# A change to a kernel

A Trainium2 kernel in raw Bass. Each change is traced through the code before it is run; then its result is given, and at the end why.

## The inputs

The reference program's inputs, by name, type and shape:

~~~text
L0_attn_x: float32 [8, 512, 128]
L0_attn_wq: float32 [128, 128]
L0_attn_bq: float32 [128]
L0_attn_wk: float32 [128, 128]
L0_attn_bk: float32 [128]
L0_attn_wv: float32 [128, 128]
L0_attn_bv: float32 [128]
L0_attn_wc: float32 [128, 128]
L0_attn_bc: float32 [128]
L0_ffn_router_w: float32 [8, 128]
L0_ffn_router_b: float32 [8]
L0_ffn_experts_inter: float32 [7, 128, 512]
L0_ffn_experts_out: float32 [7, 512, 128]
L1_attn_Wq: float32 [128, 128]
L1_attn_bq: float32 [128]
L1_attn_Wk: float32 [128, 128]
L1_attn_bk: float32 [128]
L1_attn_Wv: float32 [128, 128]
L1_attn_bv: float32 [128]
L1_attn_Wo: float32 [128, 128]
L1_attn_bo: float32 [128]
L1_ffn_signatures_raw: float32 [64, 128]
L1_ffn_knot_values: float32 [8]
L1_ffn_temperature: float32 [1]
L1_ffn_compress_w1: float32 [128, 32]
L1_ffn_compress_b1: float32 [32]
L1_ffn_compress_w2: float32 [32, 2]
L1_ffn_compress_b2: float32 [2]
L1_ffn_spline_w1: float32 [64, 2, 16]
L1_ffn_spline_b1: float32 [64, 16]
L1_ffn_spline_w2: float32 [64, 16, 1]
L1_ffn_spline_b2: float32 [64, 1]
L1_ffn_directions: float32 [64, 128]
L1_ffn_norm_gamma: float32 [128]
L1_ffn_norm_beta: float32 [128]
L1_ffn_output_scale: float32 [1]
L2_attn_Wq: float32 [128, 1024]
L2_attn_Wk: float32 [128, 1024]
L2_attn_Wv: float32 [128, 1024]
L2_attn_Wo: float32 [1024, 128]
L2_attn_bo: float32 [128]
L2_ffn_W: float32 [32, 128, 128]
L2_ffn_b: float32 [32, 128]
L2_ffn_ids: int32 [8]
L2_ffn_weights: float32 [8]
L3_attn_Wq: float32 [128, 128]
L3_attn_bq: float32 [128]
L3_attn_Wk: float32 [128, 128]
L3_attn_bk: float32 [128]
L3_attn_Wv: float32 [128, 128]
L3_attn_bv: float32 [128]
L3_ffn_gate_w: float32 [8, 128]
L3_ffn_w_up: float32 [8, 128, 512]
L3_ffn_w_down: float32 [8, 512, 128]
~~~

## The kernel

This version passes the check below. Parts that the changes do not touch are left out, as marked.

~~~python
from collections import namedtuple
from contextlib import ExitStack
import numpy as np
import concourse.bass as bass
import concourse.mybir as mybir
F32 = mybir.dt.float32
BF16 = mybir.dt.bfloat16
I32 = mybir.dt.int32
ALU = mybir.AluOpType
ACT = mybir.ActivationFunctionType
AX = mybir.AxisListType
P = 128
D = 128
B, L = 8, 512
TB = L // P
# ... lines 16 to 45 left out
    made = namedtuple("Lasting", names)(*[ALL_SEMS.ctx.enter_context(nc.semaphore(n)) for n in names.split()])
# ... lines 47 to 49 left out
def clear(nc, s, last=False):
# ... lines 51 to 58 left out
class Norm:
    def __init__(self, nc, ctx, G, s, tag, psum=None, n=1, own_xb=True, whole=0):
        sb = lambda name, shape, dt=F32: ctx.enter_context(nc.sbuf_tensor(f"{tag}_{name}", shape, dt))
        self.nc, self.G, self.s = nc, G, s
# ... lines 63 to 70 left out
        self.xn = sb("xn", [P, self.tiles, D])
        self.xnT = sb("xnT", [P, n * L])
        self.psum = psum if psum is not None else [
            ctx.enter_context(nc.psum_tensor(f"{tag}_psT{i}", [P, L], F32))[:] for i in range(min(n, 2))]
# ... lines 75 to 94 left out
    def scale(self, dve, turn, src, dst, k=0):
# ... lines 96 to 123 left out
    sb = lambda n, shape, dt=F32: ctx.enter_context(nc.sbuf_tensor(n, shape, dt))
    G = Shared()
    G.x, G.minus_half = sb("x", [P, NT + TB, D]), sb("minus_half", [P, TB])
    G.ident, G.ident16 = sb("ident", [P, P]), sb("ident16", [P, P], BF16)
    G.WcT, G.bcomb = sb("WcT", [D, D]), sb("bcomb", [P, D])
    G.M, G.gateT = sb("M", [D, KINDS, D]), sb("gateT", [D, KINDS])
    G.route = sb("route", [D, KINDS + NCT + COMP_H])
    G.table = sb("table", [NCT, T_ALL])
    G.knots, G.inv_temp, G.out_scale = sb("knots", [P, KINDS]), sb("inv_temp", [P, 1]), sb("out_scale", [P, 1])
    G.cb1, G.cw2, G.cb2 = sb("cb1", [COMP_H, 1]), sb("cw2", [COMP_H, 2]), sb("cb2", [P, 2])
    G.half_gamma, G.half_beta, G.desc = sb("half_gamma", [P, D]), sb("half_beta", [P, D]), sb("desc", [P, KINDS])
# ... lines 135 to 239 left out
def adapters_ffn(nc, G, tag, load_ahead=None):
    with ExitStack() as ctx:
        sb = lambda n, shape, dt=F32: ctx.enter_context(nc.sbuf_tensor(f"{tag}_{n}", shape, dt))
        pb = lambda n: [ctx.enter_context(nc.psum_tensor(f"{tag}_ps_{n}{i}", [P, L], F32)) for i in range(3)]
        s = semaphores(nc, "v_chain p_chain var_ready rstd_ready minus_ready xn_ready x_shifted xnT_psum xnT_ready "
                           "y_ready x_added")
        turned, y = pb("xT"), pb("y")
        N = Norm(nc, ctx, G, s, tag, [], own_xb=False, whole=B)
        minus, xn, xnT = sb("minus", [P, NT]), sb("xn2", [P, 3, TB, D]), sb("xnT2", [D, 3, L])
# ... lines 249 to 257 left out
                def add_to_x(b):
                    dve.wait_ge(s.y_ready, b + 1)
                    dve.wait_ge(s.x_shifted, b + 1)
                    dve.tensor_tensor(G.x[:, tiles(b)], y[b % 3][:].rearrange("p (t d) -> p t d", d=D), G.x[:, tiles(b)],
                                      ALU.add).then_inc(s.x_added, 1)
# ... lines 263 to 358 left out
def linear_experts_products(nc, own, G, inp):
    up, down = inp["L3_ffn_w_upT"], inp["L3_ffn_w_down"]
    E, I = up.shape[0], up.shape[1]
# ... lines 362 to 397 left out
def linear_experts_ffn(nc, G, tag, out=None):
    E = KINDS
    HALVES = NT // WT
    HB = B // HALVES
    NY, NZ = 5, 3
    with ExitStack() as ctx:
        sb = lambda n, shape, dt=F32: ctx.enter_context(nc.sbuf_tensor(f"{tag}_{n}", shape, dt))
        pb = lambda n, shape: ctx.enter_context(nc.psum_tensor(f"{tag}_ps_{n}", shape, F32))
# ... lines 406 to 409 left out
        N = Norm(nc, ctx, G, s, tag, [], own_xb=False, whole=B)
        xT = sb("xT", [D, B, L])
        turned = [turned_ps[:], y[NY - 1][:].rearrange("p e d -> p (e d)")]
# ... lines 413 to 415 left out
        T = RankTiles(rest=sb("rest", [P, WT, KINDS])[:], top=sb("top", [P, WT])[:], desc=G.desc[:])
        half = lambda h: slice(h * WT, (h + 1) * WT)
# ... lines 418 to 559 left out
    sb = lambda n, shape, dt=F32: ctx.enter_context(nc.sbuf_tensor(n, shape, dt))
    G.routerT, G.router_b = sb("routerT", [D, KINDS]), sb("router_b", [P, KINDS])
    G.upto, G.ones = sb("upto", [P, P]), sb("ones", [P, P])
# ... lines 563 to 578 left out
    NP = 4
# ... lines 580 to 600 left out
def capacity_experts_ffn(nc, G, inp, tag, rest):
    E = KINDS - 1
    I = inp["L0_ffn_experts_inter"].shape[2]
    C = I // P
    Q = SLOT_TILES
    QUARTER = 1 << 5
    QUARTERS = CAP // QUARTER
    W = D + KINDS
    NX = 4
    with ExitStack() as ctx:
        sb = lambda n, shape, dt=F32: ctx.enter_context(nc.sbuf_tensor(f"{tag}_{n}", shape, dt))
        pb = lambda n, shape: ctx.enter_context(nc.psum_tensor(f"{tag}_ps_{n}", shape, F32))
# ... lines 613 to 628 left out
        rows, empty = sb("rows", [P, NT, W]), sb("empty", [P, Q, W])
        xn = rows[:, :, 0:D]
        N = Norm(nc, ctx, G, s, tag, [], own_xb=False, whole=B)
        minus, xnT = sb("minus", [P, NT]), sb("xnT2", [D, 2, L])
# ... lines 633 to 653 left out
        logits_ps, prefix, total = up[0], up[2], up[3]
        with nc.Block() as block:
# ... lines 656 to 753 left out
            def _(dve):
                do = Chain(dve, s.v_chain)
                te = lambda ap: ap[:, 0:NT * KINDS].rearrange("p (t e) -> p t e", e=KINDS)
                def choose():
# ... lines 758 to 768 left out
                    T = RankTiles(rest=second[:], top=top[:], desc=G.desc[:])
# ... lines 770 to 867 left out
            def _(act):
                def normalise(b):
                    act.wait_ge(s.minus_ready, b + 1)
                    for t in range(b * TB, (b + 1) * TB):
                        act.activation(xn[:, t, :], G.x[:, t, :], ACT.Identity, bias=minus[:, t:t + 1],
                                       scale=N.rstd[:, t:t + 1]).then_inc(s.xn_ready, 1)
# ... lines 874 to 962 left out
SB = 2
def segment_attention_prepare(nc, ctx, G, inp):
    sb = lambda n, shape, dt=F32: ctx.enter_context(nc.sbuf_tensor(n, shape, dt))
    G.seg_w = {n: sb(f"seg_{n}", [D, D]) for n in ("wq", "wk", "wv", "wc")}
    G.seg_bq, G.seg_bk = sb("seg_bq", [D, 1]), sb("seg_bk", [D, 1])
    G.seg_bv, G.seg_bc = sb("seg_bv", [D, 1]), sb("seg_bc", [P, D])
    G.seg_P = sb("seg_P", [P, SB, TB, P])
# ... lines 970 to 981 left out
def segment_attention(nc, G, tag, rest):
    SEG = 32
    NS = L // SEG
    ST = P // SEG
    SCALE = float(np.float32(1.0) / np.sqrt(np.float32(8)))
    with ExitStack() as ctx:
        sb = lambda n, shape, dt=F32: ctx.enter_context(nc.sbuf_tensor(f"{tag}_{n}", shape, dt))
        pb = lambda n: [ctx.enter_context(nc.psum_tensor(f"{tag}_ps_{n}{j}", [P, 512], F32)) for j in range(SB)]
# ... lines 990 to 993 left out
        q_ps, k_ps, v_ps, g_ps = pb("q"), pb("k"), pb("v"), pb("g")
        N = Norm(nc, ctx, G, s, tag, [], own_xb=False, whole=B)
        minus, xn, xnT = sb("minus", [P, NT]), sb("xn2", [P, SB, TB, D]), sb("xnT2", [D, SB, L])
# ... lines 997 to 999 left out
        pT = sb("pT", [P, SB, TB, SEG])
        sg, mg, rg = sb("sg", [NS, SB, NS]), sb("mg", [NS, SB]), sb("rg", [NS, SB])
        pgT, gT, fT = sb("pgT", [NS, SB, NS]), sb("gT", [D, SB, NS]), sb("fT", [D, SB, L])
        W = G.seg_w
        tiles = lambda j: slice(j * TB, (j + 1) * TB)
        by_tile = lambda ps: ps[:].rearrange("p (t d) -> p t d", d=D)
        with nc.Block() as block:
# ... lines 1007 to 1010 left out
            def _(pe):
# ... lines 1012 to 1035 left out
                def scores(j):
                    i = j % SB
                    pe.wait_ge(s.q_ready, j + 1)
                    pe.wait_ge(s.k_ready, j + 1)
                    for t in range(TB):
                        ts = slice(t * P, (t + 1) * P)
                        last = pe.matmul(k_ps[i][:, ts], qT[:, i, ts], kT[:, i, ts], start=True, stop=True)
                    last.then_inc(s.s_psum, 1)
                    pe.wait_ge(s.vg_ready, j + 1)
                    pe.matmul(g_ps[i][0:NS, 128:128 + NS], qT[:, i, 0:L:SEG], kT[:, i, 0:L:SEG], start=True, stop=True
                              ).then_inc(s.sg_psum, 1)
# ... lines 1047 to 1050 left out
                def products(j):
                    i = j % SB
                    pe.wait_ge(s.v_ready, j + 1)
                    stir(pe, G, q_ps[i][:], 2)
                    pe.wait_ge(s.p_ready, ST * (j + 1))
                    for t in range(TB):
                        last = pe.matmul(q_ps[i][:, t * P:(t + 1) * P], v[:, i, t, :], G.seg_P[:, i, t, :],
                                         start=True, stop=True)
                    last.then_inc(s.fused_psum, 1)
                    pe.wait_ge(s.pgT_ready, j + 1)
                    pe.matmul(g_ps[i][:, 384:384 + NS], vg[:, i], pgT[:, i], start=True, stop=True).then_inc(s.gout_psum, 1)
# ... lines 1062 to 1083 left out
            def _(dve):
# ... lines 1085 to 1089 left out
                def shift(j):
# ... lines 1091 to 1093 left out
                    for a in range(ST):
                        rows = slice(a * SEG, (a + 1) * SEG)
# ... lines 1096 to 1137 left out
                def add_to_x(j):
                    dve.wait_ge(s.out_psum, j + 1)
                    dve.wait_ge(s.x_shifted, j + 1)
                    dve.tensor_tensor(G.x[:, tiles(j)], by_tile(v_ps[j % SB]), G.x[:, tiles(j)], ALU.add).then_inc(s.x_added, 1)
# ... lines 1142 to 1159 left out
            def _(pool):
# ... lines 1161 to 1172 left out
                def place(j):
# ... lines 1174 to 1178 left out
                    for a in range(ST):
                        rows = slice(a * SEG, (a + 1) * SEG)
# ... lines 1181 to 1193 left out
            def _(act):
                def normalise(j):
# ... lines 1196 to 1198 left out
                    for t in range(TB):
                        n = j * TB + t
                        act.activation(xn[:, j % SB, t, :], G.x[:, n, :], ACT.Identity, bias=minus[:, n:n + 1],
                                       scale=N.rstd[:, n:n + 1]).then_inc(s.xn_ready, 1)
# ... lines 1203 to 1249 left out
def spline_prepare(nc, own, G, inp):
    s = semaphores(nc, "sp_loaded sp_chain desc_made")
    raw = own.enter_context(nc.sbuf_tensor("raw", [D, NCT], F32))
    q, neg, sm = (own.enter_context(nc.sbuf_tensor(n, [D, NCT], F32)) for n in ("sq", "sneg", "ssum"))
# ... lines 1254 to 1273 left out
    def signatures(dve):
# ... lines 1275 to 1283 left out
        acc = sm[:, 0:KINDS]
# ... lines 1285 to 1295 left out
def spline_ffn(nc, G, tag, rest=None, late=None):
    NR = KINDS + NCT
    HALVES = 2
    HT = NT // HALVES
    HB = B // HALVES
    ND, NZ = 3, 3
    with ExitStack() as ctx:
        sb = lambda n, shape, dt=F32: ctx.enter_context(nc.sbuf_tensor(f"{tag}_{n}", shape, dt))
        pb = lambda n, shape: ctx.enter_context(nc.psum_tensor(f"{tag}_ps_{n}", shape, F32))
# ... lines 1305 to 1308 left out
        N = Norm(nc, ctx, G, s, tag, [], own_xb=False, whole=B)
        SH = [P, NT, KINDS]
        minus, xn, xnT = sb("minus", [P, NT]), sb("xn", [P, NT, D]), sb("xnT", [D, B, L])
        route, rows = sb("route", [P, NT, NR]), sb("rows", [P, NT, T_DIR])
# ... lines 1313 to 1318 left out
        turned = [pb(f"turned{i}", [P, L]) for i in range(2)]
# ... lines 1320 to 1325 left out
        with nc.Block() as block:
# ... lines 1327 to 1533 left out
            def _(pe):
# ... lines 1535 to 1596 left out
                for h in range(HALVES):
                    first = h * HB
# ... lines 1599 to 1603 left out
                    spare = unused if h == 0 else comp_ps[:]
# ... lines 1605 to 1628 left out
def narrow_prepare(nc, ctx, G, inp, k):
    sb = lambda n, shape, dt=F32: ctx.enter_context(nc.sbuf_tensor(f"n{k}_{n}", shape, dt))
    R = f"L{k}_attn_"
    scale = float(np.float32(1.0) / np.sqrt(np.float32(W8)))
    G.nw = sb("w", [D, 3 * D])
    G.nb = sb("b", [P, 3 * D])
# ... lines 1635 to 1637 left out
        G.nwo, G.nbo = sb("wo", [D, D]), sb("bo", [P, D])
        G.rope = sb("rope", [P, 2, TB, 2, W8 // 2])
        loads += [(G.nwo[:], inp[R + "Wo"]), (G.nbo[:], row_layout(inp[R + "bo"])), *((G.rope[:, :, :, h], inp["rope"]) for h in range(2))]
    G.lanes = [sb(f"lanes{i}", [P, 2, H * TB, LANE], BF16) for i in range(2 if k == 1 else 1)]
    G.v_pad = [sb(f"v_pad{i}", [P, H * TB, 32]) for i in range(2)]
# ... lines 1643 to 1662 left out
def narrow_attention(nc, G, k, tag, own):
    once = k == 1
    made, loaded, load, scale_queries, clear_values, clear_lanes = own
    QH = 4
    LAG = 3 if once else 2
    PB = H // 2
    PAIRS = B * PB
    PU = 2 * TB
    UNITS = PAIRS * PU
    QUADS = PAIRS // 2
    NA, NK = (3, 3) if once else (4, 2)
    NS, NF, NR = 3, 3, 4
    FIRST = 2
    NP = 24 if once else 20
# ... lines 1677 to 1681 left out
    with ExitStack() as ctx:
        sb = lambda n, shape, dt=F32: ctx.enter_context(nc.sbuf_tensor(f"{tag}_{n}", shape, dt))
        pb = lambda n, shape, dt=F32: ctx.enter_context(nc.psum_tensor(f"{tag}_ps_{n}", shape, dt))
# ... lines 1685 to 1689 left out
        sa = [pb(f"a{i}", [P, 512]) for i in range(NA)]
        st = [pb(f"t{i}", [P, 512]) for i in range(NK)]
        o_ps, ot_ps = pb("o", [P, L]), pb("ot", [P, TB, P])
        ot_flat = ot_ps[:].rearrange("p t k -> p (t k)")
        early = [ot_flat, st[0][:], st[1][:], o_ps[:]]
        N = Norm(nc, ctx, G, s, tag, [ot_flat], own_xb=False)
# ... lines 1696 to 1698 left out
        pT = sb("pT", [P, NP, L])
        oT, ao, rs = sb("oT", [P, L]), sb("ao", [P, TB, H, W8]), sb("rs", [P, TB, QH])
        if once:
# ... lines 1702 to 1704 left out
            sr, t1 = sb("sr", [P, PU]), sb("t1", [P, TB, D])
            aoT, minus = sb("aoT", [D, L]), sb("minus", [P, TB])
        else:
            first, sum1, rec1 = sb("first", [P, NF, PU, L]), sb("sum1", [P, NR * PU]), sb("rec1", [P, NR * PU])
# ... lines 1709 to 1720 left out
        with nc.Block() as block:
            @block.sync
            def _(sp):
# ... lines 1724 to 1733 left out
                def part_of_lanes(j, pairs, done):
                    rows = slice(pairs.start * PU, pairs.stop * PU)
# ... lines 1736 to 1739 left out
                def turn_shifted(g):
                    j, pair = divmod(g, PB)
# ... lines 1742 to 1769 left out
            def _(pe):
# ... lines 1771 to 1789 left out
                def score(n):
                    g, t, a = n // PU, n % PU // 2, head_of(n)
                    j, pair = divmod(g, PB)
# ... lines 1793 to 1802 left out
                def scores(g, t):
                    if t == 0:
                        lanes_here(g)
                    n = PU * g + 2 * t
                    bank_free(n + 1)
                    score(n)
                    score(n + 1)
                def by_keys_and_score(p, i, a):
                    n = PU * p + 2 * i + a
                    j, pair = divmod(p, PB)
# ... lines 1813 to 1824 left out
                def by_keys(p, i, a):
                    n = PU * p + 2 * i + a
                    if n >= NK:
                        pe.wait_ge(s.probs_ready, n - NK + 1)
                    pe.wait_ge(s.normal_ready, NORMS_BY_DVE * (p + 1))
                    pe.wait_ge(s.rest_ready, p + 1)
                    for t in range(TB):
                        last = pe.transpose(st[n % NK][:, t * P:(t + 1) * P],
                                            first[:, p % NF, 2 * t + a, i * P:(i + 1) * P], G.ident[:])
                    last.then_inc(s.keys_psum, 1)
                def products(m):
                    q, kt = divmod(m, TB)
                    j = 2 * q // PB
                    if m == 0:
                        pe.wait_ge(made.v_cleared, 2)
                        pe.wait_ge(made.v_set, 2)
                    if q * 2 % PB == 0 and kt == 0:
                        pe.wait_ge(s.v_ready, j + 1)
                    pe.wait_ge(s.probs_ready, PU * (2 * q + 1) + 2 * kt + 2)
                    if q and kt == 0:
                        pe.wait_ge(s.sums_ready, q)
                    for c in range(QH):
                        g = 2 * q + c // 2
                        last = pe.matmul(o_ps[32 * c:32 * c + 32, :], G.v_pad[j % 2][:, (g % PB * TB + kt) * 2 + c % 2, :],
                                         pT[:, (PU * g + 2 * kt + c % 2) % NP, :], start=(kt == 0), stop=(kt == TB - 1))
                    last.then_inc(s.pv_done, 1)
# ... lines 1851 to 1916 left out
            def _(dve):
# ... lines 1918 to 1961 left out
                def maximum(n):
                    dve.wait_ge(s.score_psum, n + 1)
                    dve.tensor_reduce(neg_max[:, column(n):column(n) + 1], sa[n % NA][:], AX.X, ALU.max, negate=True
                                      ).then_inc(s.max_ready, 1)
                def invert_sums(g):
                    dve.wait_ge(s.first_ready, PU * (g + 1))
                    n = g % NR * PU
                    dve.reciprocal(rec1[:, n:n + PU], sum1[:, n:n + PU]).then_inc(s.inverse_ready, 1)
                    dve.wait_ge(s.inverse_ready, g + 1)
# ... lines 1971 to 1984 left out
                def add_to_x(j, step):
                    if once and step:
                        dve.wait_ge(s.biased, j + 1)
                        dve.wait_ge(s.proj_psum, j + 1)
                        dve.tensor_tensor(x_of(j), ot_ps[:], t1[:], ALU.add).then_inc(s.x_added, 1)
                    elif step:
                        dve.wait_ge(s.out_ready, QH * (j + 1))
                        dve.tensor_tensor(x_of(j), x_of(j), ao[:].rearrange("p t h w -> p t (h w)"), ALU.add
                                          ).then_inc(s.x_added, 1)
                        dve.wait_ge(s.x_added, j + 1)
# ... lines 1995 to 2019 left out
                for p in range(PAIRS):
                    j, r = divmod(p, PB)
                    for slot_no in range(PU):
# ... lines 2023 to 2025 left out
                        if not once and p + 1 < PAIRS:
# ... lines 2027 to 2032 left out
                        if j and at == (2, 4):
                            add_to_x(j - 1, 0)
                        if j and at == (2, 7):
                            add_to_x(j - 1, 1)
# ... lines 2037 to 2052 left out
                add_to_x(B - 1, 0)
                add_to_x(B - 1, 1)
            @block.gpsimd
            def _(pool):
# ... lines 2057 to 2077 left out
                def copy_v(j):
                    pool.wait_ge(s.qkv_added, TB * (j + 1))
                    if j >= 2:
                        pool.wait_ge(s.pv_done, TB * QH * (j - 1))
                    do(pool.tensor_copy(G.v_pad[j % 2][:, :, 0:W8], qkv[:, 2]))
                    pool.engine_nop().then_inc(s.v_ready, 1)
# ... lines 2084 to 2094 left out
                def add_out_bias(j):
                    if j:
                        pool.wait_ge(s.x_added, j)
                    do(pool.tensor_tensor(t1[:], x_of(j), G.nbo[:].unsqueeze(1).to_broadcast([P, TB, D]), ALU.add))
# ... lines 2099 to 2104 left out
                def shift(g):
                    j, pair = divmod(g, PB)
                    pool.wait_ge(s.max_ready, PU * (g + 1))
                    pool.wait_ge(s.lanes_first, 32 * (j + 1))
                    pool.wait_ge(s.lanes_turned, 32 * (j + 1))
                    part = lambda i: pair_rows(j, pair)[:, :, SHIFT + i]
# ... lines 2111 to 2116 left out
                def normalise_rest(g):
                    pool.wait_ge(s.inverse_ready, g + 1)
                    for u in range(NORMS_BY_DVE, PU):
                        n, f = g % NR * PU + u, first[:, g % NF, u, :]
# ... lines 2121 to 2124 left out
                if once:
                    negate_means(0)
                    pool.wait_ge(made.nw_loaded, loaded)
                    pool.wait_ge(made.lanes_set, 3 * len(G.lanes))
# ... lines 2129 to 2138 left out
                copy_v(0)
# ... lines 2140 to 2146 left out
                for p in range(PAIRS):
                    j, r = divmod(p, PB)
                    if once and p + LAG - 1 < PAIRS:
                        shift(p + LAG - 1)
                    if not once and p + 1 < PAIRS:
                        normalise_rest(p + 1)
                    if j + 1 < B:
# ... lines 2154 to 2159 left out
                        if r == 2:
                            copy_high(j + 1, 1)
                            copy_v(j + 1)
# ... lines 2163 to 2177 left out
            def _(act):
                def copy_xnT(j, of_ps):
# ... lines 2180 to 2182 left out
                    act.activation(N.xnT[:], of_ps, ACT.Copy).then_inc(s.xnT_ready, 1)
                def first_exp(n):
                    act.wait_ge(s.max_ready, n + 1)
                    g = n // PU
                    if g >= NF:
                        act.wait_ge(s.keys_psum, PU * (g - NF + 1))
                    act.activation(first[:, g % NF, n % PU, :], sa[n % NA][:], ACT.Exp, bias=neg_max[:, n:n + 1],
                                   accum_out=sum1[:, n % (NR * PU):n % (NR * PU) + 1]).then_inc(s.first_ready, 1)
                def probs(n):
                    act.wait_ge(s.keys_psum, n + 1)
                    if n >= NP:
                        g, u = divmod(n - NP, PU)
                        act.wait_ge(s.pv_done, TB * (g // 2) + u // 2 + 1)
                    act.activation(pT[:, n % NP, :], st[n % NK][:], ACT.Exp).then_inc(s.probs_ready, 1)
                def copy_sums(q):
                    act.wait_ge(s.pv_done, TB * (q + 1))
                    if q:
                        act.wait_ge(s.sumsT_psum, q)
                    act.activation(oT[:], o_ps[:], ACT.Copy).then_inc(s.sums_ready, 1)
                def copy_heads(j):
# ... lines 2203 to 2205 left out
                    act.activation(aoT[:], ot_flat, ACT.Copy).then_inc(s.aoT_ready, 1)
                def normalise(j, t):
# ... lines 2208 to 2210 left out
                    act.activation(N.xn[:, t, :], G.x[:, j * TB + t, :], ACT.Identity, bias=minus[:, t:t + 1],
                                   scale=N.rstd[:, t:t + 1]).then_inc(s.xn_ready, 1)
                def split_high(j):
# ... lines 2214 to 2219 left out
                    act.activation(slot(j, HI), qk, ACT.Copy).then_inc(s.hi_ready, 1)
# ... lines 2221 to 2224 left out
                copy_xnT(0, sa[0][:])
# ... lines 2226 to 2228 left out
                copy_xnT(1, sa[1][:])
# ... lines 2230 to 2234 left out
                for p in range(PAIRS):
                    j, r = divmod(p, PB)
                    for slot_no in range(PU):
# ... lines 2238 to 2240 left out
                        if not once and p + LAG < PAIRS:
# ... lines 2242 to 2255 left out
        clear(nc, s + made)
WH = 64
NS = 2
def wide_prepare(nc, ctx, G, inp, inbound):
    sb = lambda n, shape, dt=F32: ctx.enter_context(nc.sbuf_tensor(f"w_{n}", shape, dt))
    I = H * WH
    G.ww = {n: sb(n, [D, I]) for n in ("Wq", "Wk", "Wv")}
    G.wwo, G.wbo = sb("wo", [P, I // P, D]), sb("bo", [P, D])
    G.alibi = sb("alibi", [P, H, L])
# ... lines 2265 to 2267 left out
    def load(sp):
        for n, sem in zip(("Wq", "Wk", "Wv"), (inbound.wq_loaded, inbound.wk_loaded, inbound.wv_loaded)):
            sp.dma_start(G.ww[n][:], inp["L2_attn_" + n]).then_inc(sem, 16)
# ... lines 2271 to 2282 left out
        dve.wait_ge(s.alibi_ready, h + 1)
    return s, load, make_distance, make_alibi
def wide_attention(nc, G, tag, own):
    inbound, made, make_distance, make_alibi = own
    SCALE = float(WH) ** -0.5
    LAG = 2
    PB = H // 2
# ... lines 2290 to 2375 stand in the diff
                    j, pair = divmod(g, PB)
                    if j and pair == 0:
                        pe.wait_ge(s.out_ready, j)
                    pe.matmul(acc_ps[:], G.wwo[:, pair, :], pairT[:, g % 2, :], start=(pair == 0),
# ... lines 2380 to 2393 stand in the diff
                    if n >= len(spare):
                        pe.wait_ge(s.v_first, n - len(spare) + 1)
                    pe.matmul(spare[n % len(spare)][:], xnT[0][:, t * P:(t + 1) * P],
# ... lines 2397 to 2416 stand in the diff
                pe.wait_ge(s.xnT_ready, 1)
                pe.wait_ge(inbound.wq_loaded, 16)
                pe.wait_ge(inbound.wk_loaded, 16)
                for g in range(LAG + 1):
                    project_q(g)
                    project_k(g)
                    if g == 0:
                        pe.wait_ge(inbound.wv_loaded, 16)
                    for n in range(2 * TB):
                        if n // len(spare) == g:
                            first_v_product(n)
# ... lines 2428 to 2469 stand in the diff
            def _(dve):
                do = Chain(dve, s.v_chain)
                def copy_k(g):
# ... lines 2473 to 2497 stand in the diff
                        part = e[:, g % NF, 2 * t + a, 0:width(t)]
                        dve.tensor_scalar(part, part, rec[:, n:n + 1], None, ALU.mult).then_inc(s.normal_ready, 1)
                def copy_v(n):
                    dve.wait_ge(s.v_psum, n + 1)
# ... lines 2502 to 2508 stand in the diff
                        do.free(dve.bn_stats(N.stats[:, t, :], G.x[:, j * TB + t, :]))
                def normalise(j):
                    if j:
                        dve.wait_ge(s.xnT_psum, j)
                    dve.wait_ge(s.rstd_ready, j + 1)
                    for t in range(TB):
                        dve.tensor_scalar(N.xn[:, t, :], G.x[:, j * TB + t, :], N.mv[:, t, 0:1], N.rstd[:, t:t + 1],
                                          ALU.subtract, ALU.mult).then_inc(s.xn_ready, 1)
                def add_to_x(j):
                    x = x_of(j)
                    if j == 0:
# ... lines 2520 to 2526 stand in the diff
                N.aggregate(dve, do)
                normalise(0)
                statistics(1)
                N.aggregate(dve, do)
                for g in range(LAG + 1):
                    copy_k(g)
                    if g == 0:
                        normalise(1)
# ... lines 2535 to 2576 stand in the diff
                make_distance(pool)
                for j in range(B):
                    N.gpsimd(pool, j + 1)
                    pool.wait_ge(s.rstd_ready, j + 1)
            @block.scalar
            def _(act):
                def copy_q(g):
# ... lines 2584 to 2590 stand in the diff
                        act.wait_ge(s.max_ready, n + 1)
# ... lines 2592 to 2610 stand in the diff
                        act.wait_ge(s.outT_psum, j)
                    act.activation(outT[:], acc_ps[:], ACT.Copy).then_inc(s.out_ready, 1)
                def copy_xnT(j):
                    act.wait_ge(s.xnT_psum, j + 1)
                    if j >= 2:
                        act.wait_ge(s.k_psum, PB * (j - 1))
# ... lines 2617 to 2623 stand in the diff
                    act.activation(vw[0][:, t, half * 512:(half + 1) * 512], spare[n % len(spare)][:], ACT.Copy
                                   ).then_inc(s.v_first, 1)
                copy_xnT(0)
                copy_q(0)
# ... lines 2628 to 2665 stand in the diff
def program(nc, inp, out, stages=ALL):
    with ExitStack() as ctx:
        ALL_SEMS.ctx, ALL_SEMS.made, ALL_SEMS.free, ALL_SEMS.lasting = ctx, 0, [], ()
        inbound = lasting(nc, "wq_loaded wk_loaded wv_loaded wo_loaded")
        G = setup(nc, ctx, inp)
        wide, rest = None, None
        for n, stage in enumerate(stages):
# ... lines 2673 to 2704 left out
def layout(inputs):
    a = {k: np.ascontiguousarray(v) for k, v in inputs.items()}
    turned = {"L3_ffn_w_upT": a.pop("L3_ffn_w_up").transpose(0, 2, 1), "L3_ffn_gate_wT": a.pop("L3_ffn_gate_w").T}
    turned["L0_ffn_router_wT"] = a.pop("L0_ffn_router_w").T
    turned |= {f"L0_attn_{n}T": a.pop(f"L0_attn_{n}").T for n in ("wq", "wk", "wv", "wc")}
    turned["L1_ffn_signatures_rawT"] = a.pop("L1_ffn_signatures_raw").T
    turned |= {f"L3_attn_{n}T": a.pop(f"L3_attn_{n}").T for n in ("Wq", "Wk", "Wv")}
    a.update({k: np.ascontiguousarray(v) for k, v in turned.items()})
# ... lines 2713 to 2730 left out
~~~

## The check

Each version is built for the chip and then run in the instruction-level simulator with its race detector on. The run must end, and the outputs must be finite and agree with the reference within bounds. A version can fail by a data race, a semaphore race, a deadlock, NaN or inf, wrong values, a read of memory that it has not written, or a refusal by the build. The simulator fills memory that was never written with NaN and refuses most reads of bytes that still belong to an earlier tile.

## Change 1, to the kernel above

~~~diff
--- before.py
+++ after.py
@@ -2290,86 +2290,94 @@
     PAIRS = B * PB
     PU = 2 * TB
     UNITS = PAIRS * PU
-    NF, NP = 3, 8
+    NF = 3
+    TURNS = ((0,), (1,), (2, 3))
+    TU = 2 * len(TURNS)
     with ExitStack() as ctx:
         sb = lambda n, shape, dt=F32: ctx.enter_context(nc.sbuf_tensor(f"{tag}_{n}", shape, dt))
         pb = lambda n, shape, dt=F32: ctx.enter_context(nc.psum_tensor(f"{tag}_ps_{n}", shape, dt))
         s = semaphores(nc, "v_chain p_chain var_ready rstd_ready xn_ready xnT_psum xnT_ready v_psum v_copied q_psum "
                        "q_ready k_psum k_ready score_psum max_ready first_ready inverse_ready normal_ready keys_psum "
                        "probs_ready pv_done pair_ready acc_done out_ready outT_psum x_added v_first_psum v_first")
-        sa = [pb(f"a{i}", [P, 512]) for i in range(2)]
+        sa = [[pb(f"a{i}{k}", [P, 512]) for i in range(2)] for k in range(2)]
         st = [pb(f"t{i}", [P, 512]) for i in range(2)]
-        o_ps = [pb(f"o{i}", [P, 512]) for i in range(2)]
-        acc_ps, misc = pb("acc", [P, 512]), pb("misc", [P, 512])
-        N = Norm(nc, ctx, G, s, tag, [misc[:]], own_xb=False)
-        spare = [o_ps[0], o_ps[1], acc_ps, st[0], st[1]]
+        acc_ps, vo_ps = pb("acc", [P, 512]), pb("vo", [P, 512])
+        N = Norm(nc, ctx, G, s, tag, [vo_ps[:]], own_xb=False)
+        q_ps, k_ps = sa[0]
+        spare = [acc_ps, st[0], st[1], vo_ps]
         xnT = [N.xnT, sb("xnT1", [P, L])]
         vw = [sb(f"v{i}", [P, TB, H * WH]) for i in range(2)]
         q_side = [sb(f"q_side{i}", [P, L]) for i in range(NS)]
         k_side = [sb(f"k_side{i}", [P, L]) for i in range(NS)]
         neg_max, total, rec = sb("neg_max", [P, UNITS]), sb("total", [P, UNITS]), sb("rec", [P, UNITS])
-        e, pT = sb("e", [P, NF, PU, L]), sb("pT", [P, NP, L])
+        e, pT = sb("e", [P, NF, PU, L]), sb("pT", [P, TU, L])
         pairT, outT, t1 = sb("pairT", [P, 2, L]), sb("outT", [D, L]), sb("t1", [P, TB, D])
         x_of = lambda j: G.x[:, j * TB:(j + 1) * TB, :]
         width = lambda t: (t + 1) * P
+        def turned(kt, a):
+            m = min(kt, len(TURNS) - 1)
+            return 2 * m + a, sum(L - c * P for c in TURNS[m] if c < kt) if m == len(TURNS) - 1 else 0
+        def unit_width(m):
+            return sum(L - kt * P for kt in TURNS[m])
         with nc.Block() as block:
             @block.tensor
             def _(pe):
                 def project_q(g):
                     j, pair = divmod(g, PB)
-                    before = g - LAG - 2
-                    jp, r = divmod(before, PB)
                     if g:
-                        pe.wait_ge(s.k_ready, g)
-                    if before == -1:
-                        pe.wait_ge(s.xnT_ready, 2)
-                    if before >= 0:
-                        pe.wait_ge(s.v_copied, min(before + 1, 2 * TB * (B - 1)))
-                        if r == 1 and jp:
-                            pe.wait_ge(s.x_added, jp)
+                        pe.wait_ge(s.q_ready, g)
+                        pe.wait_ge(s.max_ready, PU * (g - 1 if g <= LAG else g - 2) + 6)
                     if j and pair == 0:
                         pe.wait_ge(s.xnT_ready, j + 1)
-                    pe.matmul(misc[:], G.ww["Wq"][:, pair * P:(pair + 1) * P], xnT[j % 2][:], start=True, stop=True
+                    pe.matmul(q_ps[:], G.ww["Wq"][:, pair * P:(pair + 1) * P], xnT[j % 2][:], start=True, stop=True
                               ).then_inc(s.q_psum, 1)
                 def project_k(g):
                     j, pair = divmod(g, PB)
-                    pe.wait_ge(s.q_ready, g + 1)
-                    pe.matmul(misc[:], G.ww["Wk"][:, pair * P:(pair + 1) * P], xnT[j % 2][:], start=True, stop=True
+                    if g:
+                        pe.wait_ge(s.k_ready, g)
+                    pe.matmul(k_ps[:], G.ww["Wk"][:, pair * P:(pair + 1) * P], xnT[j % 2][:], start=True, stop=True
                               ).then_inc(s.k_psum, 1)
                 def scores(g, t):
-                    pe.wait_ge(s.q_ready, g + 1)
-                    pe.wait_ge(s.k_ready, g + 1)
+                    n = PU * g + 2 * t
+                    if t == 0:
+                        made = min(g + 2, PAIRS) if g >= LAG else g + 1
+                        pe.wait_ge(s.q_ready, made)
+                        pe.wait_ge(s.k_ready, made)
+                    if n >= 4:
+                        pe.wait_ge(s.max_ready, n - 2)
                     for a in range(2):
-                        n = PU * g + 2 * t + a
-                        if n >= 2:
-                            pe.wait_ge(s.max_ready, n - 1)
                         rows = slice(a * WH, (a + 1) * WH)
-                        pe.matmul(sa[a][:, 0:width(t)], q_side[g % NS][rows, t * P:(t + 1) * P],
+                        pe.matmul(sa[t % 2][a][:, 0:width(t)], q_side[g % NS][rows, t * P:(t + 1) * P],
                                   k_side[g % NS][rows, 0:width(t)], start=True, stop=True
                                   ).then_inc(s.score_psum, 1)
-                def by_keys(g, kt):
-                    if kt == 0:
+                def by_keys(g, m):
+                    if m == 0:
                         pe.wait_ge(s.normal_ready, PU * (g + 1))
                     for a in range(2):
-                        n = PU * g + 2 * kt + a
+                        n = TU * g + 2 * m + a
                         if n >= 2:
                             pe.wait_ge(s.probs_ready, n - 1)
-                        for t in range(kt, TB):
-                            last = pe.transpose(st[a][:, t * P:(t + 1) * P], e[:, g % NF, 2 * t + a, kt * P:(kt + 1) * P],
-                                                G.ident[:])
+                        for kt in TURNS[m]:
+                            first = turned(kt, a)[1] - kt * P
+                            for t in range(kt, TB):
+                                last = pe.transpose(st[a][:, first + t * P:first + (t + 1) * P],
+                                                    e[:, g % NF, 2 * t + a, kt * P:(kt + 1) * P], G.ident[:])
                         last.then_inc(s.keys_psum, 1)
                 def products(g, kt):
                     j, pair = divmod(g, PB)
-                    pe.wait_ge(s.probs_ready, PU * g + 2 * kt + 2)
-                    if g >= 2 and kt == 0:
-                        pe.wait_ge(s.pair_ready, g - 1)
-                    if j and pair == 0 and kt == 0:
-                        pe.wait_ge(s.v_copied, 2 * TB * j)
+                    if kt == 0:
+                        if g:
+                            pe.wait_ge(s.pair_ready, g)
+                        pe.wait_ge(s.v_copied, min(g + 1, 2 * TB * (B - 1)))
+                        if j and pair >= 1:
+                            pe.wait_ge(s.x_added, j)
+                    pe.wait_ge(s.probs_ready, TU * g + 2 * min(kt, len(TURNS) - 1) + 2)
                     on = slice(kt * P, L)
                     for a in range(2):
+                        unit, first = turned(kt, a)
                         c = (2 * pair + a) * WH
-                        pe.matmul(o_ps[g % 2][a * WH:(a + 1) * WH, on], vw[j % 2][:, kt, c:c + WH],
-                                  pT[:, (PU * g + 2 * kt + a) % NP, on],
+                        pe.matmul(vo_ps[a * WH:(a + 1) * WH, on], vw[j % 2][:, kt, c:c + WH],
+                                  pT[:, unit, first:first + L - kt * P],
                                   start=(kt == 0), stop=(kt == TB - 1)).then_inc(s.pv_done, 1)
                 def output(g):
                     pe.wait_ge(s.pair_ready, g + 1)
@@ -2380,14 +2388,15 @@
                               stop=(pair == PB - 1)).then_inc(s.acc_done, 1)
                 def v_product(n):
                     j, r = divmod(n, PB)
-                    pe.wait_ge(s.k_ready, n + LAG + 2)
+                    if n:
+                        pe.wait_ge(s.pair_ready, n)
                     pe.wait_ge(s.xnT_ready, j + 2)
                     if r == 1 and j:
                         pe.wait_ge(s.x_added, j)
                     if r == 5 and j + 2 < B:
                         pe.wait_ge(s.xnT_ready, j + 3)
                     t, half = n % (2 * TB) // 2, n % 2
-                    pe.matmul(misc[:], xnT[(n // (2 * TB) + 1) % 2][:, t * P:(t + 1) * P],
+                    pe.matmul(vo_ps[:], xnT[(n // (2 * TB) + 1) % 2][:, t * P:(t + 1) * P],
                               G.ww["Wv"][:, half * 512:(half + 1) * 512], start=True, stop=True).then_inc(s.v_psum, 1)
                 def first_v_product(n):
                     t, half = divmod(n, 2)
@@ -2397,20 +2406,16 @@
                               G.ww["Wv"][:, half * 512:(half + 1) * 512], start=True, stop=True).then_inc(s.v_first_psum, 1)
                 def out_T(j):
                     pe.wait_ge(s.out_ready, j + 1)
-                    pe.wait_ge(s.k_ready, min(PAIRS, PB * (j + 1) + LAG + 3))
-                    if j:
-                        pe.wait_ge(s.x_added, j)
-                    for t in range(TB):
-                        last = pe.transpose(misc[:, t * P:(t + 1) * P], outT[:, t * P:(t + 1) * P], G.ident[:])
+                    pe.wait_ge(s.pair_ready, min(PAIRS, PB * (j + 1) + 1))
+                    for t in range(TB):
+                        last = pe.transpose(vo_ps[:, t * P:(t + 1) * P], outT[:, t * P:(t + 1) * P], G.ident[:])
                     last.then_inc(s.outT_psum, 1)
                 def norm_T(j):
                     pe.wait_ge(s.xn_ready, TB * (j + 2))
-                    if j == 0:
-                        pe.wait_ge(s.k_ready, LAG + 1)
                     if j > 0:
-                        pe.wait_ge(s.k_ready, PB * (j - 1) + 5 + LAG + 2)
-                    for t in range(TB):
-                        last = pe.transpose(misc[:, t * P:(t + 1) * P], N.xn[:, t, :], G.ident[:])
+                        pe.wait_ge(s.pair_ready, PB * (j - 1) + 5)
+                    for t in range(TB):
+                        last = pe.transpose(vo_ps[:, t * P:(t + 1) * P], N.xn[:, t, :], G.ident[:])
                     last.then_inc(s.xnT_psum, 1)
                 stir(pe, G, acc_ps[:], 8)
                 norm_T(-1)
@@ -2428,42 +2433,32 @@
                     if g < LAG:
                         for t in range(TB):
                             scores(g, t)
+                pe.wait_ge(s.v_first, 2 * TB)
                 norm_T(0)
-                pe.wait_ge(s.v_first, 2 * TB)
                 pe.wait_ge(inbound.wo_loaded, 32)
                 for g in range(PAIRS):
                     j, r = divmod(g, PB)
-                    ahead, further = g + LAG < PAIRS, g + LAG + 1 < PAIRS
-                    by_keys(g, 0)
+                    further = g + LAG + 1 < PAIRS
                     if further:
                         project_q(g + LAG + 1)
-                    if ahead:
-                        scores(g + LAG, 0)
-                    if g:
-                        products(g - 1, TB - 1)
-                    products(g, 0)
-                    if ahead:
-                        scores(g + LAG, 1)
-                    by_keys(g, 1)
-                    if further:
-                        project_k(g + LAG + 1)
-                    by_keys(g, 2)
                     if r == 1 and j:
                         out_T(j - 1)
                     if r == 5 and j + 2 < B:
                         norm_T(j + 1)
-                    if ahead:
-                        scores(g + LAG, 2)
-                    products(g, 1)
-                    products(g, 2)
-                    if ahead:
-                        scores(g + LAG, 3)
-                    by_keys(g, 3)
+                    by_keys(g, 0)
+                    if further:
+                        project_k(g + LAG + 1)
+                    by_keys(g, 1)
+                    if j + 1 < B:
+                        v_product(g)
+                    by_keys(g, 2)
                     if g:
                         output(g - 1)
-                    if j + 1 < B:
-                        v_product(g)
-                products(PAIRS - 1, TB - 1)
+                    for kt in range(TB):
+                        products(g, kt)
+                    if g + LAG < PAIRS:
+                        for t in range(TB):
+                            scores(g + LAG, t)
                 output(PAIRS - 1)
                 out_T(B - 1)
             @block.vector
@@ -2473,25 +2468,25 @@
                     dve.wait_ge(s.k_psum, g + 1)
                     if g >= NS:
                         dve.wait_ge(s.score_psum, PU * (g - NS + 1))
-                    dve.tensor_copy(k_side[g % NS][:], misc[:]).then_inc(s.k_ready, 1)
+                    dve.tensor_copy(k_side[g % NS][:], k_ps[:]).then_inc(s.k_ready, 1)
                 def bias_and_maximum(g, t):
                     if g < PB and t == 0:
                         for a in range(2):
                             make_alibi(dve, 2 * g + a)
                     if g >= NF and t == 0:
-                        dve.wait_ge(s.keys_psum, PU * (g - NF + 1))
+                        dve.wait_ge(s.keys_psum, TU * (g - NF + 1))
                     for a in range(2):
                         n = PU * g + 2 * t + a
                         h = 2 * (g % PB) + a
                         dve.wait_ge(s.score_psum, n + 1)
-                        dve.tensor_tensor_reduce(e[:, g % NF, 2 * t + a, 0:width(t)], sa[a][:, 0:width(t)],
+                        dve.tensor_tensor_reduce(e[:, g % NF, 2 * t + a, 0:width(t)], sa[t % 2][a][:, 0:width(t)],
                                                  G.alibi[:, h, (TB - 1 - t) * P:L], -1.0, 3e38, ALU.add, ALU.min,
                                                  neg_max[:, n:n + 1]).then_inc(s.max_ready, 1)
-                def invert(g):
-                    dve.wait_ge(s.first_ready, PU * (g + 1))
-                    n = PU * g
-                    dve.reciprocal(rec[:, n:n + PU], total[:, n:n + PU]).then_inc(s.inverse_ready, 1)
-                    dve.wait_ge(s.inverse_ready, g + 1)
+                def invert(g, half):
+                    n = PU * g + half * TB
+                    dve.wait_ge(s.first_ready, n + TB)
+                    dve.reciprocal(rec[:, n:n + TB], total[:, n:n + TB]).then_inc(s.inverse_ready, 1)
+                    dve.wait_ge(s.inverse_ready, 2 * g + half + 1)
                 def normalise_probs(g, t):
                     for a in range(2):
                         n = PU * g + 2 * t + a
@@ -2502,7 +2497,7 @@
                     if n >= 2 * TB:
                         dve.wait_ge(s.pv_done, PU * PB * (n // (2 * TB)))
                     t, half = n % (2 * TB) // 2, n % 2
-                    dve.tensor_copy(vw[(n // (2 * TB) + 1) % 2][:, t, half * 512:(half + 1) * 512], misc[:]
+                    dve.tensor_copy(vw[(n // (2 * TB) + 1) % 2][:, t, half * 512:(half + 1) * 512], vo_ps[:]
                                     ).then_inc(s.v_copied, 1)
                 def statistics(j):
                     for t in range(TB):
@@ -2520,7 +2515,7 @@
                         dve.wait_ge(inbound.wo_loaded, 32)
                     do(dve.tensor_tensor(t1[:], x, G.wbo[:].unsqueeze(1).to_broadcast([P, TB, D]), ALU.add))
                     dve.wait_ge(s.outT_psum, j + 1)
-                    dve.tensor_tensor(x, misc[:].rearrange("p (t d) -> p t d", d=D), t1[:], ALU.add
+                    dve.tensor_tensor(x, vo_ps[:].rearrange("p (t d) -> p t d", d=D), t1[:], ALU.add
                                       ).then_inc(s.x_added, 1)
                     dve.wait_ge(s.x_added, j + 1)
                 statistics(0)
@@ -2535,42 +2530,37 @@
                     if g < LAG:
                         for t in range(TB):
                             bias_and_maximum(g, t)
-                invert(0)
-                for t in range(TB):
-                    normalise_probs(0, t)
+                for half in range(2):
+                    invert(0, half)
+                    normalise_probs(0, 2 * half)
+                    normalise_probs(0, 2 * half + 1)
                 for g in range(PAIRS):
                     j, r = divmod(g, PB)
-                    ahead = g + LAG < PAIRS
                     if g + 1 < PAIRS:
-                        invert(g + 1)
+                        invert(g + 1, 0)
                         normalise_probs(g + 1, 0)
                         normalise_probs(g + 1, 1)
-                    if ahead:
-                        bias_and_maximum(g + LAG, 0)
-                    if g + 1 < PAIRS:
-                        normalise_probs(g + 1, 2)
-                    if ahead:
-                        bias_and_maximum(g + LAG, 1)
-                    if g + 1 < PAIRS:
-                        normalise_probs(g + 1, 3)
+                    if r == 1 and j:
+                        add_to_x(j - 1)
                     if g + LAG + 1 < PAIRS:
                         copy_k(g + LAG + 1)
-                    if r == 1 and j:
-                        add_to_x(j - 1)
-                    if ahead:
-                        bias_and_maximum(g + LAG, 2)
+                    if j + 1 < B:
+                        copy_v(g)
                     if j + 2 < B:
                         if r == 3:
                             dve.wait_ge(s.xn_ready, TB * (j + 2))
                             statistics(j + 2)
                         if r == 4:
                             N.aggregate(dve, do)
-                    if ahead:
-                        bias_and_maximum(g + LAG, 3)
+                    if g + 1 < PAIRS:
+                        invert(g + 1, 1)
+                        normalise_probs(g + 1, 2)
+                        normalise_probs(g + 1, 3)
                     if r == 4 and j + 2 < B:
                         normalise(j + 2)
-                    if j + 1 < B:
-                        copy_v(g)
+                    if g + LAG < PAIRS:
+                        for t in range(TB):
+                            bias_and_maximum(g + LAG, t)
                 add_to_x(B - 1)
             @block.gpsimd
             def _(pool):
@@ -2584,7 +2574,7 @@
                     act.wait_ge(s.q_psum, g + 1)
                     if g >= NS:
                         act.wait_ge(s.score_psum, PU * (g - NS + 1))
-                    act.activation(q_side[g % NS][:], misc[:], ACT.Copy, scale=SCALE).then_inc(s.q_ready, 1)
+                    act.activation(q_side[g % NS][:], q_ps[:], ACT.Copy, scale=SCALE).then_inc(s.q_ready, 1)
                 def exps(g, t):
                     for a in range(2):
                         n = PU * g + 2 * t + a
@@ -2592,19 +2582,19 @@
                         part = e[:, g % NF, 2 * t + a, 0:width(t)]
                         act.activation(part, part, ACT.Exp, bias=neg_max[:, n:n + 1], scale=-1.0,
                                        accum_out=total[:, n:n + 1]).then_inc(s.first_ready, 1)
-                def copy_probs(g, kt):
+                def copy_probs(g, m):
                     for a in range(2):
-                        n = PU * g + 2 * kt + a
+                        n = TU * g + 2 * m + a
                         act.wait_ge(s.keys_psum, n + 1)
-                        if n >= NP:
-                            act.wait_ge(s.pv_done, n - NP + 1)
-                        on = slice(kt * P, L)
-                        act.activation(pT[:, n % NP, on], st[a][:, on], ACT.Copy).then_inc(s.probs_ready, 1)
+                        if g and m == 0:
+                            act.wait_ge(s.pv_done, PU * g)
+                        act.activation(pT[:, 2 * m + a, 0:unit_width(m)], st[a][:, 0:unit_width(m)], ACT.Copy
+                                       ).then_inc(s.probs_ready, 1)
                 def copy_pair(g):
                     act.wait_ge(s.pv_done, PU * (g + 1))
                     if g >= 2:
                         act.wait_ge(s.acc_done, g - 1)
-                    act.activation(pairT[:, g % 2, :], o_ps[g % 2][:], ACT.Copy).then_inc(s.pair_ready, 1)
+                    act.activation(pairT[:, g % 2, :], vo_ps[:], ACT.Copy).then_inc(s.pair_ready, 1)
                 def copy_out(j):
                     act.wait_ge(s.acc_done, PB * (j + 1))
                     if j:
@@ -2617,7 +2607,7 @@
                         act.wait_ge(s.v_first_psum, 2 * TB)
                         if j > 2:
                             act.wait_ge(s.v_psum, 2 * TB * (j - 2))
-                    act.activation(xnT[j % 2][:], misc[:], ACT.Copy).then_inc(s.xnT_ready, 1)
+                    act.activation(xnT[j % 2][:], vo_ps[:], ACT.Copy).then_inc(s.xnT_ready, 1)
                 def copy_first_v(n):
                     act.wait_ge(s.v_first_psum, n + 1)
                     t, half = divmod(n, 2)
@@ -2628,38 +2618,33 @@
                 for n in range(len(spare)):
                     copy_first_v(n)
                 copy_q(1)
-                for t in range(TB):
-                    exps(0, t)
                 for n in range(len(spare), 2 * TB):
                     copy_first_v(n)
                 for t in range(TB):
+                    exps(0, t)
+                copy_q(2)
+                for t in range(2):
                     exps(1, t)
-                copy_q(2)
                 copy_xnT(1)
                 for g in range(PAIRS):
                     j, r = divmod(g, PB)
-                    ahead = g + LAG < PAIRS
-                    if r == 1 and j:
-                        copy_out(j - 1)
-                    copy_probs(g, 0)
                     if g + LAG + 1 < PAIRS:
                         copy_q(g + LAG + 1)
-                    if ahead:
-                        exps(g + LAG, 0)
-                    copy_probs(g, 1)
-                    if ahead:
-                        exps(g + LAG, 1)
-                    copy_probs(g, 2)
-                    if g:
-                        copy_pair(g - 1)
                     if r == 5 and j + 2 < B:
                         copy_xnT(j + 2)
-                    if ahead:
-                        exps(g + LAG, 2)
-                    copy_probs(g, 3)
-                    if ahead:
-                        exps(g + LAG, 3)
-                copy_pair(PAIRS - 1)
+                    copy_probs(g, 0)
+                    if g + 1 < PAIRS:
+                        exps(g + 1, 2)
+                    copy_probs(g, 1)
+                    copy_probs(g, 2)
+                    if g + 1 < PAIRS:
+                        exps(g + 1, 3)
+                    copy_pair(g)
+                    if r == 0 and j:
+                        copy_out(j - 1)
+                    if g + LAG < PAIRS:
+                        exps(g + LAG, 0)
+                        exps(g + LAG, 1)
                 copy_out(B - 1)
         clear(nc, s + made)
 ALL = ("ffn0", "attn0", "ffn0", "ffn1", "attn1", "ffn1", "ffn2", "attn2", "ffn2", "ffn3", "attn3", "ffn3")
~~~

### Trace

1. Hunks in order.
 - Constants: `NP` goes; `TURNS = ((0,), (1,), (2, 3))` and `TU = 6` come.
 - PSUM: `sa` becomes 2x2 banks, `st` stays 2, `acc_ps` 1, `vo_ps` 1; `q_ps, k_ps = sa[0]`; `spare` has 4 entries; `pT` has 6 slots.
 - PE: waits in `project_q`, `project_k`, `scores`, `by_keys`, `products`, `v_product`, `out_T`, `norm_T`, and the loop order.
 - DVE: `copy_k`, `bias_and_maximum`, `invert(g, half)`, `copy_v`, `add_to_x`, order.
 - ACT: `copy_q`, `copy_probs`, `copy_pair`, `copy_xnT`, order.

2. PSUM space: 4 + 2 + 1 + 1 = 8 banks of 2 KiB, exactly the eight the Trainium skill gives per partition. Before: 2+2+2+1+1 = 8. In SBUF, `pT` shrinks from 8 to 6 slots, so nothing grows.

3. Layout of `turned`. kt=0: unit 0+a, first 0. kt=1: unit 2+a, first 0. kt=2: m=2, sum over c<2 in (2,3) is 0; kt=3: sum is L-256 = 256. `unit_width` is 512, 384, 256+128 = 384. In `by_keys`, `first = turned - kt*P`: kt=1, t=1..3 writes 0..384; kt=2 writes 0..256; kt=3, first = 256-384 = -128, t=3 gives 256..384. `products` reads `first:first+L-kt*P`: kt=3 reads 256..384. Widths agree, and every byte that `copy_probs` reads is written.

4. Prologue banks. `norm_T(-1)` uses `vo_ps`, then `copy_xnT(0)`. `project_q(0)` writes sa[0][0], `project_k(0)` sa[0][1]. First V products n=0..3 go at g=0 to acc, st0, st1, vo; n=4..7 at g=1 with `v_first >= n-3`. vo at n=3 follows `xnT_ready >= 1`, so the copy has read it. The stir of acc is on PE earlier. `n // 4 == g` covers 0..7 for g in 0,1. 
 The order within a trip is project_q, project_k, V products, then `scores(g, t)` if g<2 (unprinted lines between are few).

5. `scores(0, 0)`: made = 1, so q_ready>=1 and k_ready>=1; sa[0] free. t=1 uses sa[1], n=2, no wait. t=2: n=4, `max_ready >= 2`, frees sa[0]. t=3: n=6, max>=4. Then `project_q(1)`: q_ready>=1, max_ready >= 8*0+6 = 6, so units 4,5 on sa[0] are read. `project_k(1)`: k_ready>=1, bank freed by the same wait. `scores(1,0)`: made 2; n=8, max>=6. t=1: n=10, max>=8: units 6,7 on sa[1] read. `project_q(2)`: max >= 8+6 = 14, units 12,13 on sa[0]. In the main loop `project_q(3)`: g>LAG, max >= 8*1+6 = 14, the last scores then being those of pair 1. `project_q(4)` at trip 1 comes after scores(2): 8*2+6 = 22, right. scores(2) at trip 0 needs q_ready, k_ready >= min(4, PAIRS) = 4, that is copies 0..3, matching project 3. At trip PAIRS-3 made reaches PAIRS; later it stays there. Good.

6. Is a q/k side slot overwritten early? `copy_q(g)` waits score_psum >= 8(g-1): `copy_q(3)` needs 16, pairs 0 and 1 scored. `copy_q(2)` needs 8. Pair 1's scores are issued before project_q(2), so no cycle.

7. vo_ps order in a trip g: out_T (r=1), norm_T (r=5), v_product, products. `v_product(g)` waits pair_ready>=g (previous products read), x_added>=j at r=1, xnT_ready at r=5. `products(g,0)` waits pair_ready>=g, v_copied >= min(g+1, 56), x_added>=j for pair>=1. With j=7 no v_product; v_copied total 8*7 = 56. For norm_T at r=5: pair_ready >= 8(j-1)+5, while g = 8j+5. Does that free vo? The previous occupant is products(g-1), read by `copy_pair(g-1)`, count g = 8j+5. The wait is on 8 fewer, 8j-3. But norm_T is called with j+1, as `norm_T(j + 1)`: inside, j' = j+1, so 8j+5 = g. Closed. After it, products(g) must follow the copy_xnT: v_product at r=5 waits xnT_ready j+3 when j+2<B; the condition j+1<B then holds too. Closed.
 out_T(j-1) at g=8j+1: inside min(PAIRS, 8j+1) = g. For out_T(7): min(64, 65) = 64. Closed.

8. `norm_T(0)` at prologue: vo last held first V n=3 and n=7; `v_first >= 8` precedes it. The next vo writer is v_product(0), with xnT_ready>=2. Good. Does ACT order agree? ACT: copy_xnT(0), copy_q(0), first_v 0..3, copy_q(1), first_v 4..7, exps(0), copy_q(2), exps(1,0..1), copy_xnT(1). PE at g=1: project_q(1) needs max>=6, which DVE supplies once copy_k(0) and scores(0) pass; then V 4..7 need v_first 1..4. PE scores(1) needs q_ready 2. DVE at g=0 runs copy_k(0), normalise(1), bias(0,t). normalise(1) waits xnT_psum>=1 and rstd. Fine. PE project_q(2): max>=14 from DVE bias(1). copy_q(2) is behind exps(0), max 8. Good; xn_ready>=8 for norm_T(0) comes from normalise(1).

9. Main loop trip 0. DVE: invert(0,0) needs first_ready 4, from exps(0); then invert(0,1); normalise(0). Trip: invert(1,0) needs first_ready 12, from exps(1,0..1) on ACT prologue. PE: project_q(3) needs q_ready 3, then by_keys(0,0) needs normal 8; project_k(3); by_keys(0,1); v_product(0) needs pair_ready none and xnT_ready 2. ACT: copy_q(3), copy_probs(0,0), exps(1,2), probs 1, probs 2, exps(1,3), copy_pair(0), exps(2,0..1). by_keys(0,2) waits probs_ready >= 3, 4. DVE: copy_k(3), copy_v(0), invert(1,1) needs first_ready 16 from exps(1,3), which sits after probs 2; probs 2 needs PE keys 6, which needs v_product only issued. No cycle. bias(2) needs scores(2) after products(0), needing v_copied 1. Good.

10. Trip 1 normal: by_keys(1,0) needs normal 16, supplied in trip 0. copy_xnT(j+2) at r=5 on ACT precedes copy_probs; norm_T on PE precedes by_keys; it needs xn_ready 4(j+3)... inside j'=j+1, TB*(j+3), given by `normalise(j+2)` at r=4. Index j+2 counts from 0, so total 4(j+3). Matches. The DVE's r=3 statistics wait TB*(j+2), already produced.
 copy_out(j-1) at r=0 of j: acc_done >= 8j, given by output(8j-1), which PE issues in trip 8j before products; ACT reaches it after copy_pair. outT_psum >= j-1 was earlier. out_T(j-1) in trip 8j+1 needs out_ready j. output(8j), the next acc start, waits out_ready j in trip 8j+1. No cycle. DVE add_to_x(j-1) at r=1 needs outT_psum j, before by_keys. Good; DVE before it normalises g+1's first half, needing first_ready supplied in the preceding ACT trip.

11. Is pT reuse ordered? copy_probs(g,0) waits pv_done >= 8g on both a; later units follow on ACT's queue after that wait. pv_done 8g counts all of pair g-1. Good. In `by_keys`, n = 6g+2m+a waits probs_ready n-1, so copy n-2 on st[a] has read. First use n=0,1 on st: first V banks are freed by v_first 8.
 `bias_and_maximum(g)` waits keys_psum >= 6(g-2), all transposes of pair g-3. Good.

12. The `first_ready` count: exps order must be by n. Prologue 0..7, 8..11; trip 0: 12,13, 14,15, then 16..19. Ordered. invert(g,0) waits 8g+4, invert(g,1) 8g+8. inverse_ready 2g+half+1 matches. No other printed wait uses it.

13. Does `copy_v` clobber vw in use? n>=8 waits pv_done >= 64*(n//8), pairs through the batch before. products read vw[j%2] with v_copied >= g+1 > 8j: all of batch j's V is copied, at g=8j count 8j+1 asks for the ninth of the next as well. At j=7 it is 56. Trip g=8: copy_v(8) waits pv_done 64, pairs 0..7, done. xnT rewriting: copy_xnT(j+2) waits on k_psum >= 8(j+1), while project_q/k run 3 ahead: at r=5 of j, project_q(8j+8) is issued ahead of norm_T and waits xnT_ready j+2, from the earlier batch. Is it reading xnT[(j+1)%2], not the written slot j%2. Last reader of slot j%2: project k 8j+7, k_psum 8j+8 = PB*(j+1). Closed; v_psum 2*TB*j covers V products of batch j from that slot.

14. PSUM accumulation in vo: kt=0 `start` for a=0 clears rows 0-63, a=1 rows 64-127, distinct quadrants. kt=0 covers all 512 columns, the rest accumulate. Sound.

15. Weighing. The riskiest new access is PE rewriting `vo_ps` between projection, norm turn, output turn and products; in the main loop it closes on `pe.wait_ge(s.pair_ready, n)`, `xnT_ready`, `v_copied` and `x_added`. At trip 8j+1 with j=7, no v_product: products wait x_added 7. The final out_T(7) waits pair_ready 64. One remaining spot: r=0 trips have out_T not yet issued, hence the skipped x_added wait is harmless. No fault is found; a pass is forecast.

Verdict before the run: it passes the check (chance of passing: 82 in 100).

### Result

The version passed the check. It also gave the right result on a Trainium2 chip.

## Why change 1 passed

A near version failed with a data race:

~~~text
PsumBankConflict: PSUM bank conflict (core 0): PE WRITE(s7_ps_a00) and the earlier Activation READ(s7_ps_a00) both use PSUM bank 0, partitions 0-31, and nothing orders them: the earlier instruction is Activation instruction #1155 and engine PE is only synchronized with Activation instructions through #1146.
Prior Instruction I-22273 : ACT Activation wait:S[stage16]>=8 out=[dt.float32@s7_q_side0_set:[[512, 128], [1, 512]]] in=[dt.float32@s7_ps_a00_set:[[512, 128], [1, 512]], 0, 0.125, 0] func=ActivationFunctionType.Copy  update:S[stage13]++1
[cut]
~~~

From that version to this one:

~~~diff
--- before.py
+++ after.py
@@ -2326,6 +2326,6 @@
                     j, pair = divmod(g, PB)
                     if g:
-                        pe.wait_ge(s.k_ready, g)
-                        pe.wait_ge(s.max_ready, PU * (min(g, LAG + 1) - 1) + 6 if g <= LAG else PU * (g - 2) + 6)
+                        pe.wait_ge(s.q_ready, g)
+                        pe.wait_ge(s.max_ready, PU * (g - 1 if g <= LAG else g - 2) + 6)
                     if j and pair == 0:
                         pe.wait_ge(s.xnT_ready, j + 1)
@@ -2334,4 +2334,6 @@
                 def project_k(g):
                     j, pair = divmod(g, PB)
+                    if g:
+                        pe.wait_ge(s.k_ready, g)
                     pe.matmul(k_ps[:], G.ww["Wk"][:, pair * P:(pair + 1) * P], xnT[j % 2][:], start=True, stop=True
                               ).then_inc(s.k_psum, 1)
@@ -2339,6 +2341,7 @@
                     n = PU * g + 2 * t
                     if t == 0:
-                        pe.wait_ge(s.q_ready, min(g + LAG, PAIRS) if g >= LAG else g + 1)
-                        pe.wait_ge(s.k_ready, min(g + LAG, PAIRS) if g >= LAG else g + 1)
+                        made = min(g + 2, PAIRS) if g >= LAG else g + 1
+                        pe.wait_ge(s.q_ready, made)
+                        pe.wait_ge(s.k_ready, made)
                     if n >= 4:
                         pe.wait_ge(s.max_ready, n - 2)
~~~

The easiest place to break is `q_ps`, which is now `sa[0][0]`. Projections and scores both write it, and ACT reads each q product from it.

The near version's message names PE writing `s7_ps_a00` after an Activation read of it that nothing orders. The read has scale 0.125, writes `s7_q_side0` and waits for 8. That is `copy_q(2)`, since `PU * (g - NS + 1)` = 8. The next PE write of that bank is `project_q(3)` in trip 0, so that is the pair; the write after it, in `scores(2, 0)`, waits for `q_ready` 4.

There `project_q(3)` waited only for `s.k_ready` 3 and `s.max_ready` 14. DVE raises both, and before it did so it had waited for nothing that follows `copy_q(2)`, so neither shows that ACT has read the bank. Here `pe.wait_ge(s.q_ready, g)` waits for 3, which `copy_q(2)` raises. The `s.k_ready` wait moves to `project_k`, whose bank DVE reads.

Only g = 3 was open. `project_q(1)` and `project_q(2)` follow `scores(0, 0)` and `scores(1, 0)`, which wait for `q_ready` 1 and 2. From g = 4 on, the previous trip's scores wait for `q_ready` g.

The rule is the message's: two engines' accesses to one PSUM bank and the same partitions must be ordered. The Trainium skill's PSUM page says such an overlap raises `PSUM_COLLISION` on the chip. The near version on a chip: not run.

The trace in hindsight. Step 5 decided it, but only in part. It cites `q_ready>=1` for `project_q(1)`. For `project_q(3)`, the one trip that nothing else covers, it gives only "max >= 8*1+6 = 14", which does not order `copy_q(2)`. Step 9 does name the deciding wait, "project_q(3) needs q_ready 3", but only while looking for a cycle.

Step 4, "unprinted lines between are few", is false: that loop is printed without a gap. Step 5, "At trip PAIRS-3 made reaches PAIRS", is false: `scores(62, 0)` at trip PAIRS-4 = 60 already has min(64, 64). Step 13, "the ninth of the next as well", is false: at g = 8j the count 8j+1 asks for the first V copy of the next batch, which has only eight.

Step 15 named `vo_ps` as the riskiest access; the near version's fault was in `sa[0][0]`. No verdict rested on left-out lines. The pass agrees with the no-deadlock findings of steps 8 to 10.

To carry over. When a PSUM bank comes to be shared by projections and scores, check for each rewrite that a wait covers the semaphore of the engine that read the previous contents. Do so above all on the first main-loop trip, where no earlier scores wait stands in for it.
